# S5 block: first half's D·fx term moved from TensorE to VectorE, Sin table warmed early, ScalarE and VectorE instruction order revised around the first scan

A Trainium2 kernel in raw Bass, reviewed for correctness before it was run.

## The reference

~~~python
import numpy as np
import jax
import jax.numpy as jnp
def _softmax(x, axis=-1):
    return jax.nn.softmax(x, axis=axis)
def _gelu(x):
    return jax.nn.gelu(x, approximate=True)
def _silu(x):
    return jax.nn.silu(x)
def _sigmoid(x):
    return jax.nn.sigmoid(x)
def _layernorm(x, axis=-1, eps=1e-05):
    m = jnp.mean(x, axis=axis, keepdims=True)
    v = jnp.var(x, axis=axis, keepdims=True)
    return (x - m) / jnp.sqrt(v + eps)
def _scatter_add(tgt, idx, src, axis=0):
    return tgt.at[idx].add(src)
def _segment_sum(src, seg, n):
    return jax.ops.segment_sum(src, seg, n)
kernel_name = 'mk_conv_preact_d1_conv_nchw384_r4_08fc31'
def setup_inputs(seed: int=0):
    np.random.seed(seed)
    _w = jnp.asarray
    def _rec_inputs():
        import jax
        import jax.numpy as jnp
        _gk = jax.random.key(seed)
        x = -0.0002221 + 1 * jax.random.normal(jax.random.fold_in(_gk, 1), (16, 96, 16, 16), jnp.float32)
        return x
    x = _rec_inputs()
    def _L0_conv_setup():
        import jax, jax.numpy as jnp
        import numpy as np
        BANDLIMIT = 0.5
        STEP_SCALE = 1.0
        LN_EPS = 1e-05
        def _layernorm(x, g, b):
            mu = jnp.mean(x, axis=-1, keepdims=True)
            xc = x - mu
            inv = jax.lax.rsqrt(jnp.mean(xc * xc, axis=-1, keepdims=True) + LN_EPS)
            return xc * inv * g + b
        key = jax.random.key(seed)
        ks = jax.random.split(key, 12)
        B, C, H, W = (16, 96, 16, 16)
        P = 48
        x = jax.random.normal(ks[0], (B, C, H, W), dtype=jnp.float32)
        ln1_g = 1.0 + 0.1 * jax.random.normal(ks[1], (C,), dtype=jnp.float32)
        ln1_b = 0.1 * jax.random.normal(ks[2], (C,), dtype=jnp.float32)
        lam_re = -(0.3 + jax.random.uniform(ks[3], (P,), dtype=jnp.float32))
        lam_im = jnp.pi * jnp.arange(P, dtype=jnp.float32)
        Lambda = jnp.stack([lam_re, lam_im], axis=-1)
        Bmat = jax.random.normal(ks[4], (P, C, 2), dtype=jnp.float32) / np.sqrt(C)
        Cmat = jax.random.normal(ks[5], (C, P, 2), dtype=jnp.float32) / np.sqrt(P)
        D = jax.random.normal(ks[6], (C,), dtype=jnp.float32)
        log_step = jax.random.uniform(ks[7], (P,), dtype=jnp.float32, minval=float(np.log(0.001)), maxval=float(np.log(0.1)))
        ln2_g = 1.0 + 0.1 * jax.random.normal(ks[8], (C,), dtype=jnp.float32)
        ln2_b = 0.1 * jax.random.normal(ks[9], (C,), dtype=jnp.float32)
        W_enc = jax.random.normal(ks[10], (2 * C, C), dtype=jnp.float32) / np.sqrt(C)
        W_dec = jax.random.normal(ks[11], (C, C), dtype=jnp.float32) / np.sqrt(C)
        return {'x': x, 'ln1_g': ln1_g, 'ln1_b': ln1_b, 'Lambda': Lambda, 'Bmat': Bmat, 'Cmat': Cmat, 'D': D, 'log_step': log_step, 'ln2_g': ln2_g, 'ln2_b': ln2_b, 'W_enc': W_enc, 'W_dec': W_dec}
    _L0_conv_all = _L0_conv_setup()
    _L0_conv_in = {k: v for k, v in _L0_conv_all.items() if k in ('ln1_g', 'ln1_b', 'Lambda', 'Bmat', 'Cmat', 'D', 'log_step', 'ln2_g', 'ln2_b', 'W_enc', 'W_dec')}
    del _L0_conv_all
    return {'x': x, 'L0_conv_ln1_g': _L0_conv_in['ln1_g'], 'L0_conv_ln1_b': _L0_conv_in['ln1_b'], 'L0_conv_Lambda': _L0_conv_in['Lambda'], 'L0_conv_Bmat': _L0_conv_in['Bmat'], 'L0_conv_Cmat': _L0_conv_in['Cmat'], 'L0_conv_D': _L0_conv_in['D'], 'L0_conv_log_step': _L0_conv_in['log_step'], 'L0_conv_ln2_g': _L0_conv_in['ln2_g'], 'L0_conv_ln2_b': _L0_conv_in['ln2_b'], 'L0_conv_W_enc': _L0_conv_in['W_enc'], 'L0_conv_W_dec': _L0_conv_in['W_dec']}
def reference(x, L0_conv_ln1_g, L0_conv_ln1_b, L0_conv_Lambda, L0_conv_Bmat, L0_conv_Cmat, L0_conv_D, L0_conv_log_step, L0_conv_ln2_g, L0_conv_ln2_b, L0_conv_W_enc, L0_conv_W_dec):
    import jax
    import jax.numpy as jnp
    def _L0_conv_ref(x, ln1_g, ln1_b, Lambda, Bmat, Cmat, D, log_step, ln2_g, ln2_b, W_enc, W_dec):
        import jax, jax.numpy as jnp
        import numpy as np
        BANDLIMIT = 0.5
        STEP_SCALE = 1.0
        LN_EPS = 1e-05
        def _layernorm(x, g, b):
            mu = jnp.mean(x, axis=-1, keepdims=True)
            xc = x - mu
            inv = jax.lax.rsqrt(jnp.mean(xc * xc, axis=-1, keepdims=True) + LN_EPS)
            return xc * inv * g + b
        Bsz, C, H, W = x.shape
        u = x.reshape(Bsz, C, H * W).transpose(0, 2, 1)
        fx = _layernorm(u, ln1_g, ln1_b)
        res = fx
        lam = Lambda[..., 0] + 1j * Lambda[..., 1]
        Bc = Bmat[..., 0] + 1j * Bmat[..., 1]
        Cc = Cmat[..., 0] + 1j * Cmat[..., 1]
        step = STEP_SCALE * jnp.exp(log_step)
        freqs = step / STEP_SCALE * jnp.abs(Lambda[..., 1]) / (2.0 * jnp.pi)
        mask = (freqs < BANDLIMIT * 0.5).astype(Cc.dtype)
        Cc = Cc * mask
        lam_bar = jnp.exp(lam * step)
        B_bar = ((lam_bar - 1.0) / lam)[:, None] * Bc
        Bu = jnp.einsum('ph,blh->blp', B_bar, fx.astype(B_bar.dtype))
        lam_el = jnp.broadcast_to(lam_bar, Bu.shape)
        def binop(a, b):
            return (a[0] * b[0], b[0] * a[1] + b[1])
        _, xs = jax.lax.associative_scan(binop, (lam_el, Bu), axis=1)
        y = 2.0 * jnp.real(jnp.einsum('hp,blp->blh', Cc, xs)) + D * fx
        y = jax.nn.gelu(y, approximate=False) + res
        fy = _layernorm(y, ln2_g, ln2_b)
        z = fy @ W_enc.T
        z1, z2 = jnp.split(z, 2, axis=-1)
        z = z1 * jax.nn.gelu(z2, approximate=False)
        y = z @ W_dec.T + fy
        return y.transpose(0, 2, 1).reshape(Bsz, C, H, W)
    def _gn(v, G=32, eps=1e-05):
        B_, C_, H_, W_ = v.shape
        g = v.reshape(B_, G, C_ // G, H_, W_)
        m = jnp.mean(g, axis=(2, 3, 4), keepdims=True)
        s = jnp.var(g, axis=(2, 3, 4), keepdims=True)
        return ((g - m) / jnp.sqrt(s + eps)).reshape(v.shape)
    def _ln_c(v, eps=1e-06):
        m = jnp.mean(v, axis=1, keepdims=True)
        s = jnp.var(v, axis=1, keepdims=True)
        return (v - m) / jnp.sqrt(s + eps)
    def _ln_t(v, eps=1e-05):
        m = jnp.mean(v, axis=-1, keepdims=True)
        s = jnp.var(v, axis=-1, keepdims=True)
        return (v - m) / jnp.sqrt(s + eps)
    def _to_tokens(v):
        B_, C_, H_, W_ = v.shape
        return v.reshape(B_, C_, H_ * W_).transpose(0, 2, 1)
    def _from_tokens(t, like):
        B_, C_, H_, W_ = like.shape
        return t.transpose(0, 2, 1).reshape(B_, C_, H_, W_)
    x = x + _L0_conv_ref(_gn(x), L0_conv_ln1_g, L0_conv_ln1_b, L0_conv_Lambda, L0_conv_Bmat, L0_conv_Cmat, L0_conv_D, L0_conv_log_step, L0_conv_ln2_g, L0_conv_ln2_b, L0_conv_W_enc, L0_conv_W_dec)
    return x
_drawn_inputs = setup_inputs
def setup_inputs(seed=0):
    import zlib
    import numpy as np
    out = dict(_drawn_inputs(seed))
    spreads = {}
    factors = {}
    for name, (base, spread) in spreads.items():
        noise = np.random.default_rng([zlib.crc32(name.encode()), seed]).standard_normal(out[name].shape)
        drawn = base * np.exp(spread * noise) if base else spread * noise
        out[name] = jnp.asarray(drawn.astype(out[name].dtype))
    for name, factor in factors.items():
        out[name] = (out[name] * factor).astype(out[name].dtype)
    return out
~~~

## The kernel before

This version passed the check below.

Parts that the change does not touch are left out, as marked.

~~~python
from contextlib import ExitStack
import concourse.bass as bass
from concourse import mybir
import numpy as np
ALU = mybir.AluOpType
ACT = mybir.ActivationFunctionType
F32 = mybir.dt.float32
BF16 = mybir.dt.bfloat16
I32 = mybir.dt.int32
B, C, L = 16, 96, 256
P2 = 96
T = 8
NA = L // T
HB = B // 2
HC = HB * L
RC = HB * NA
TILE = 512
NT = HC // TILE
RT = TILE // RC
CH = 128
NCH = HC // CH
QROW = 8
QSTRIP = 32
LOADS = ((0, 2), (2, 4), (4, 8), (8, 12), (12, 16))
WARM = (12, 1, 4, 2, 2)
WARM_N = 256
GROUP = 3
NGRP = GROUP * L
FIRST_PM = 2
GN_EPS = 1e-5
LN_EPS = 1e-5
POWERS = list(range(T + 1)) + [2 * T, 4 * T, 8 * T, 16 * T]
NK = len(POWERS)
K16 = POWERS.index(2 * T)
NX = 6
NDBL = 4
TWO_PI_HI = 6.28125
TWO_PI_MID = 0.0019340515136718750
TWO_PI_LO = 2 * np.pi - TWO_PI_HI - TWO_PI_MID
PI_BELOW = 3.1415925
ROUND = 1.5 * 2.0 ** 23
RSQRT_SEED = float(0x5F1FFFF9)
RSQRT_SCALE = 64.0 / 9.0
(LR, LI, LS, RHO, NRHO, G1, B1, DD, G2, B2, KV) = range(11)
NS = KV + NK
(M_NM, M_GD, M_GV, M_P, M_ID, M_SW, M_B, M_BS, M_C, M_CS, M_B1, M_WD, M_WE) = [96 * i for i in range(13)]
M_Z = M_WE + 192
ZW = QROW - 1 + QSTRIP
NM = M_Z + ZW
N_EARLY = M_SW
def s5_block(nc, x, small, mats, mask_in, out):
    ctx = ExitStack()
    with ctx:
        def sb(name, shape, dt=F32):
            return ctx.enter_context(nc.sbuf_tensor(name, shape, dt))
        def sem(name):
            return ctx.enter_context(nc.semaphore(name))
        xs = sb("xs", [C, B, L])
        gl = sb("gl", [C, 2, HC])
        xc = sb("xc", [C, 2, HC])
        sq = sb("sq", [C, 2, HC])
        fx = sb("fx", [C + 1, 2, HC])
        w = sb("w", [P2, 2, HC])
        y2 = sb("y2", [C, 2, HC])
        fy = sb("fy", [C, 2, HC])
        res = sb("res", [C, 2, HC])
        Z = sb("Z", [P2, 2, HB, NA])
        zz, gz, ost = w, y2, sq
        sm = sb("sm", [96, NS])
        mt = sb("mt", [96, NM])
        rotC = sb("rotC", [96, T, 96])
        rotS = sb("rotS", [96, T, 96])
        rotX = sb("rotX", [96, 2, NX, 96])
        bst = sb("bst", [96, C + 1])
        bt1 = sb("bt1", [96, C])
        um = sb("um", [C + 1, T, 96])
        yl = sb("yl", [96, 2, T, 96])
        dm = sb("dm", [96, 96])
        wm = sb("wm", [96, WARM_N])
        pm = sb("pm", [96, B, 96])
        bcm = sb("bcm", [128, NCH, 96], BF16)
        cmask = sb("cmask", [128, NCH + 2])
        vecs = sb("vecs", [96, 3])
        db = sb("db", [96, 1])
        tb = sb("tb", [96, 20, NK])
        sc = sb("sc", [96, 21])
        st = sb("st", [C, B, 6])
        gn = sb("gn", [C, 2, 7, HB])
        (G_VAR, G_T, G_U, G_MINUS, G_SCALE, G_SHIFT, G_BIAS) = range(7)
        gdev = sb("gdev", [C, 2, HB, 2])
        rs = sb("rs", [128, 2, 4, CH])
        upper = sb("upper", [128, 2, CH], BF16)
        parts = sb("parts", [128, 2, CH], BF16)
        ps = ctx.enter_context(nc.psum_tensor("ps", [128, 8, TILE], F32))
        in_small, in_early, in_mats, in_mask = sem("in_small"), sem("in_early"), sem("in_mats"), sem("in_mask")
        in_x = [sem(f"in_x{k}") for k in range(len(LOADS))]
        norm_steps = sem("norm_steps")
        par_steps = sem("par_steps")
        pool_chain = sem("pool_chain")
        wm_ready = sem("wm_ready")
        angles_ready = sem("angles_ready")
        sines_ready = sem("sines_ready")
# ... lines 103 to 124 left out
        bias_ready = sem("bias_ready")
        pm_ready = sem("pm_ready")
        centered = [sem("centered1"), sem("centered2")]
        squared = [sem("squared1"), sem("squared2")]
        taken = [sem("taken1"), sem("taken2")]
        variance = [sem("variance1"), sem("variance2")]
        var_read = sem("var_read")
        inv_ready = [sem("inv_ready1"), sem("inv_ready2")]
        inv_bcast = [sem("inv_bcast1"), sem("inv_bcast2")]
        fx_ready = sem("fx_ready")
        fy_ready = sem("fy_ready")
        u_done = sem("u_done")
        w_first = sem("w_first")
        w_local = [sem("w_local_a"), sem("w_local_b")]
        z_sum = sem("z_sum")
        z_seed = sem("z_seed")
        z_ready = sem("z_ready")
        y_done = sem("y_done")
        gl_ready = sem("gl_ready")
        y2_pool = sem("y2_pool")
        y2_vec = sem("y2_vec")
        enc_done = sem("enc_done")
        gz_ready = sem("gz_ready")
        zz_ready = sem("zz_ready")
        dec_done = sem("dec_done")
        res_ready = sem("res_ready")
        out_ready = sem("out_ready")
        stored = sem("stored")
        def bank(H, i):
            return ps[:, 4 * H + i, :]
        def cols(t, H, i, p=96):
            return t[0:p, H, TILE * i:TILE * (i + 1)]
        def rcols(t, H, b, p=96):
            return t[0:p, H, RC * b:RC * (b + 1)]
        def pair(t, j):
            return t.rearrange("c (b x) -> c b x", b=RT)[:, :, CH // RT * j:CH // RT * (j + 1)]
        def s(c, n=1):
            return sm[:, c:c + n]
# ... lines 163 to 174 left out
        ZD = {(0, 0): (0, 0), (0, 1): (0, 2), (0, 2): (0, 1), (0, 3): (0, 3)} | {(1, i): (1, i) for i in range(NT)}
        block = ctx.enter_context(nc.Block())
        @block.sync
        def _(sp):
# ... lines 179 to 184 left out
            for n in range(2 * NT):
                H, i = divmod(n, NT)
                sp.wait_ge(out_ready, n + 1)
                sp.dma_start(out[:, 2 * n:2 * n + 2, :],
                             cols(ost, H, i).rearrange("c (n l) -> c n l", l=L)).then_inc(stored, 16)
            sp.wait_ge(stored, 16 * 2 * NT)
        @block.gpsimd
        def _(pool):
# ... lines 193 to 196 left out
            def settle():
                pool.wait_ge(pool_chain, n[0])
            nc.gpsimd.memset(fx[96:97, :, :], 1.0).then_inc(ones_ready, 1)
            nc.gpsimd.memset(Z[:, :, :, 0:1], 0.0).then_inc(ones_ready, 1)
            def tt(o, a, b, op):
# ... lines 202 to 207 left out
            pool.wait_ge(in_small, 16)
            nc.gpsimd.tensor_tensor(db[:, :], s(DD), s(B1), ALU.mult).then_inc(db_ready, 1)
            pool.wait_ge(in_early, 16)
            nc.gpsimd.tensor_scalar(dm[:, :], m(M_ID), s(DD), None, ALU.mult).then_inc(dm_ready, 1)
            pool.wait_ge(angle_unit_ready, 1)
            ts(tbl(ANG), s(KV, NK), scol(TH), None, ALU.mult)
# ... lines 214 to 259 left out
            def second_input(H):
                yv = y2[:, H, :].rearrange("c (m b) -> c b m", b=T)
                for i in (0, 2):
                    pool.wait_ge(gl_ready, NT * H + i + 1)
                    nc.gpsimd.tensor_tensor(
                        yv[:, RT * i:RT * (i + 1), :], cols(gl, H, i).rearrange("c (b m) -> c b m", b=RT),
                        cols(fx, H, i).rearrange("c (b m) -> c b m", b=RT), ALU.add).then_inc(y2_pool, 1)
            def residual(H):
                for i in range(NT):
                    pool.wait_ge(fy_ready, NT * H + i + 1)
                    nc.gpsimd.tensor_tensor(
                        cols(res, H, i), cols(fy, H, i),
                        xs[:, HB * H + 2 * i:HB * H + 2 * i + 2, :].rearrange("c n l -> c (n l)"),
                        ALU.add).then_inc(res_ready, 1)
            combine(yl, M_C, tbl(CU, T), M_CS, tbl(SU, T), T).then_inc(yl_ready, 1)
            combine(rotX, M_ID, tbl(XCO, NX), M_SW, tbl(XSI, NX), NX).then_inc(rotx_ready, 1)
            pool.wait_ge(yl_ready, 1)
            nc.gpsimd.tensor_tensor(yl[:, 1], yl[:, 0], tbl(RK, T).unsqueeze(2).broadcast_to([96, T, 96]),
                                    ALU.mult).then_inc(yl_ready, 1)
            for H in range(2):
                second_input(H)
                if H:
                    residual(0)
            residual(1)
        @block.scalar
        def _(act):
            act.dma_start(sm[:, :], small).then_inc(in_small, 16)
            act.dma_start(cmask[:, :], mask_in).then_inc(in_mask, 16)
            act.wait_ge(in_mask, 16)
            nc.scalar.activation(bcm[:, :, :], cmask[:, 0:NCH].unsqueeze(2).broadcast_to([128, NCH, 96]),
                                 ACT.Copy).then_inc(bcm_ready, 1)
            def sines():
                act.wait_ge(angles_ready, 1)
                nc.scalar.activation(tbl(SIN), tbl(RED), ACT.Sin).then_inc(sines_ready, 1)
                nc.scalar.activation(tbl(SH), tbl(RED), ACT.Sin, scale=0.5).then_inc(sines_ready, 1)
            def scale_centering(n):
                act.wait_ge(gn_shift, 1)
                nc.scalar.activation(pm[:, n, :], m(M_P), ACT.Copy,
                                     scale=gn[:, 0, G_SCALE, n:n + 1]).then_inc(pm_act, 1)
            def rotations():
                act.wait_ge(in_mats, 16)
                act.wait_ge(cos_ready, 2)
                for b in range(T):
                    nc.scalar.activation(rotC[:, b, :], m(M_ID), ACT.Copy, scale=tbl(COS, 1, b)).then_inc(rot_ready, 1)
            def group_bias(H):
                act.wait_ge(bias_done, H + 1)
                nc.scalar.activation(gn[:, H, G_BIAS, 0:HB], bank(1, 2 * H + 1)[0:96, 2 * HB:3 * HB],
                                     ACT.Copy).then_inc(bias_ready, 1)
            def evacuate_batch(H, n, t, func, ready):
                act.wait_ge(centered[0], HB * H + 2 * (n // 2) + 2)
                if n == 0:
                    act.wait_ge(bias_ready, H + 1)
                nc.scalar.activation(
                    t[:, H, :].rearrange("c (b n a) -> c n b a", b=T, n=HB)[:, n],
                    bank(H, n // 2)[0:96, L * (n % 2):L * (n % 2 + 1)].rearrange("c (a b) -> c b a", b=T),
                    func, bias=gn[:, H, G_BIAS, n:n + 1]).then_inc(ready, 1)
            def centered_values(H, first, last):
                for n in range(first, last):
                    evacuate_batch(H, n, xc, ACT.Identity, taken[0])
# ... lines 319 to 321 left out
            def evacuate(H):
                act.wait_ge(vecs_ready, 1)
                for i in range(NT):
                    act.wait_ge(centered[1], NT * H + i + 1)
                    nc.scalar.activation(cols(sq, H, i), bank(H, i)[0:96, :], ACT.Square,
                                         bias=vecs[:, 2:3]).then_inc(squared[1], 1)
                    nc.scalar.activation(cols(xc, H, i), bank(H, i)[0:96, :], ACT.Identity,
                                         bias=vecs[:, 2:3]).then_inc(taken[1], 1)
            def first_state(H):
                act.wait_ge(u_done, NT * H + 1)
                nc.scalar.activation(rcols(w, H, 0), bank(H, 0)[0:96, 0:RC], ACT.Copy).then_inc(w_first, 1)
            def seed(H):
                act.wait_ge(z_sum, (1 + NDBL) * H + 1)
                nc.scalar.activation(
                    Z[:, H, :, 1:], bank(H, NT - 1)[0:96, 0:RC].rearrange("p (n a) -> p n a", a=NA)[:, :, 1:],
                    ACT.Copy).then_inc(z_seed, 1)
            def gelu_y(H):
                act.wait_ge(db_ready, 1)
                for i in range(NT):
                    act.wait_ge(y_done, NT * H + i + 1)
                    nc.scalar.activation(cols(gl, H, i), bank(H, i)[0:96, :], ACT.Gelu,
                                         bias=db[:, 0:1]).then_inc(gl_ready, 1)
            def gelu_z(H, i):
                act.wait_ge(enc_done, NT * H + i + 1)
                nc.scalar.activation(cols(gz, H, i), bank(*Z2[H, i])[0:96, :], ACT.Gelu,
                                     bias=vecs[:, 1:2]).then_inc(gz_ready, 1)
            for n in range(FIRST_PM, HB):
                scale_centering(n)
            sines()
            group_bias(0)
            squares(0, 0, 2)
            centered_values(0, 0, 2)
            squares(0, 2, HB)
            centered_values(0, 2, HB)
            act.wait_ge(vecs_done, 1)
            nc.scalar.activation(vecs[:, :], bank(1, 1)[0:96, 0:3], ACT.Copy).then_inc(vecs_ready, 1)
            rotations()
            group_bias(1)
            squares(1, 0, 2)
            centered_values(1, 0, 2)
            squares(1, 2, 4)
            act.wait_ge(umat_done, 1)
            nc.scalar.activation(um[:, 0:5, :], bank(0, 2)[0:97, 0:480].rearrange("c (b j) -> c b j", j=96),
                                 ACT.Copy).then_inc(um_ready, 1)
            nc.scalar.activation(um[:, 5:8, :], bank(0, 3)[0:97, 0:288].rearrange("c (b j) -> c b j", j=96),
                                 ACT.Copy).then_inc(um_ready, 1)
            squares(1, 4, HB)
            centered_values(1, 2, HB)
            act.wait_ge(ones_ready, 2)
            first_state(0)
            seed(0)
            first_state(1)
            gelu_y(0)
            seed(1)
            evacuate(0)
            gelu_y(1)
            gelu_z(0, 0)
            evacuate(1)
            for i in range(1, NT):
                gelu_z(0, i)
            for i in range(NT):
                gelu_z(1, i)
        @block.tensor
        def _(pe):
            def mm(o, lhsT, rhs, start=True, stop=True):
                return nc.tensor.matmul(o, lhsT, rhs, start=start, stop=stop)
            def group_mean(H):
                pe.wait_ge(gn_stats, HB * (H + 1))
                mm(bank(1, 2 * H)[0:96, 0:2 * HB].rearrange("c (n e) -> c n e", e=2), m(M_NM),
                   st[:, HB * H:HB * (H + 1), 1:5:3]).then_inc(gn_mean, 1)
            def group_variance(H):
                var = bank(1, 2 * H + 1)[0:96, 0:2 * HB].rearrange("c (n e) -> c n e", e=2)
                mm(var, m(M_GV), st[:, HB * H:HB * (H + 1), 2:6:3], stop=False)
                pe.wait_ge(gn_dev, H + 1)
                mm(var, m(M_GD), gdev[:, H], start=False).then_inc(gn_var, 1)
            def group_bias(H):
                pe.wait_ge(gn_shift, H + 1)
                mm(bank(1, 2 * H + 1)[0:96, 2 * HB:3 * HB], m(M_P), gn[:, H, G_SHIFT, 0:HB]).then_inc(bias_done, 1)
            def warm_up(count, free):
                for _ in range(count):
                    mm(free[0:96, 0:WARM_N], wm[:, 0:96], wm[:, :])
            def center_batch(H, n):
                if H:
                    pe.wait_ge(pm_ready, FIRST_PM + n + 1)
                elif n < FIRST_PM:
                    pe.wait_ge(pm_ready, n + 1)
                else:
                    pe.wait_ge(pm_act, n - FIRST_PM + 1)
                mm(bank(H, n // 2)[0:96, L * (n % 2):L * (n % 2 + 1)], pm[:, HB * H + n, :],
                   xs[:, HB * H + n, :]).then_inc(centered[0], 1)
            def center(H, i):
                mm(bank(H, i)[0:96, :], m(M_P), cols(y2, H, i)).then_inc(centered[1], 1)
            def variances(k, H, i):
                if i == 0:
                    pe.wait_ge(taken[k], NT * H + 1 if k else HB * H + 2)
                pe.wait_ge(squared[k], NT * H + i + 1 if k else HB * H + 2 * (i + 1))
                for g in range(NT):
                    tokens = cols(sq, H, i)[:, CH * g:CH * (g + 1)] if k else pair(cols(sq, H, g), i)
                    strip = bank(H, 0)[QSTRIP * g:QSTRIP * (g + 1), 0:CH]
                    last = mm(strip if k else strip.rearrange("c (b x) -> c b x", b=RT),
                              m(M_Z + QROW - 1 - i, QSTRIP), tokens, start=(i == 0), stop=(i == NT - 1))
                if i == NT - 1:
                    last.then_inc(variance[k], 1)
            def broadcast(k, H, between=None):
                pe.wait_ge(inv_ready[k], H + 1)
                for i in range(NT):
                    if k == 0:
                        pe.wait_ge(taken[0], HB * H + 2 * (i + 1))
                        if H == 0 and i == 2:
                            between()
                        if H == 0 and i >= 2:
                            pe.wait_ge(um_ready, i - 1)
                    else:
                        pe.wait_ge(taken[1], NT * H + i + 1)
                    for j in range(NT):
                        if k == 0:
                            last = mm(pair(bank(H, i)[0:96, :], j), bcm[:, NT * j + i, :],
                                      parts[:, H, :].rearrange("c (b x) -> c b x", b=RT))
                        else:
                            last = mm(bank(H, i)[0:96, CH * j:CH * (j + 1)], bcm[:, NT * i + j, :], parts[:, H, :])
                    last.then_inc(inv_bcast[k], 1)
            def inputs(H, i):
                pe.wait_ge(fx_ready, NT * H + i + 1)
                for j in range(RT):
                    b = RT * i + j
                    last = mm(bank(H, i)[0:96, RC * j:RC * (j + 1)], um[:, b, :], rcols(fx, H, b, 97))
                last.then_inc(u_done, 1)
            def seed_sum(H):
                pe.wait_ge(w_local[H], T - 1)
                pe.wait_ge(rotx_ready, 1)
                w7 = rcols(w, H, T - 1).rearrange("p (n a) -> p n a", a=NA)
                o = bank(H, NT - 1)[0:96, 0:RC].rearrange("p (n a) -> p n a", a=NA)
                mm(o[:, :, 1:], rotX[:, 0, 0, :], w7[:, :, 0:NA - 1], stop=False)
                mm(o[:, :, 2:], rotX[:, 0, 1, :], w7[:, :, 0:NA - 2], start=False).then_inc(z_sum, 1)
            def doubling(H, k):
                d = 2 ** (k + 1)
                pe.wait_ge(z_seed, H + 1)
                if k:
                    pe.wait_ge(z_ready, NDBL * H + k)
                o = bank(H, NT - 1)[0:96, 0:RC].rearrange("p (n a) -> p n a", a=NA)
                mm(o[:, :, d:], rotX[:, 0, 2 + k, :], Z[:, H, :, 0:NA - d]).then_inc(z_sum, 1)
            def direct(H, i):
                if i < NT - 1:
                    pe.wait_ge(w_local[H], RT * (i + 1) - 1)
                else:
                    pe.wait_ge(z_ready, NDBL * (H + 1))
                mm(bank(H, i)[0:96, :], dm[:, :], cols(fx, H, i), stop=False)
            def local_outputs(H, i):
                for j in range(RT):
                    b = RT * i + j
                    if b:
                        pe.wait_ge(w_local[H], b)
                    mm(bank(H, i)[0:96, RC * j:RC * (j + 1)], yl[:, 0, b, :], rcols(w, H, b),
                       start=False, stop=False)
            def carried_outputs(H, i):
                pe.wait_ge(z_ready, NDBL * (H + 1))
                for j in range(RT):
                    last = mm(bank(H, i)[0:96, RC * j:RC * (j + 1)], yl[:, 1, RT * i + j, :],
                              Z[:, H].rearrange("p n a -> p (n a)"), start=False, stop=(j == RT - 1))
                last.then_inc(y_done, 1)
            def encode(H, i):
                if H == 0:
                    pe.wait_ge(fy_ready, (2, 4, 4, 4)[i])
                    if i == 2:
                        pe.wait_ge(taken[1], NT + 3)
                    if i == 3:
                        pe.wait_ge(taken[1], 2 * NT)
                        pe.wait_ge(var_read, 4)
                else:
                    pe.wait_ge(fy_ready, NT + i + 1)
                    pe.wait_ge(out_ready, (1, 2, 3, 4)[i])
                mm(bank(*Z1[H, i])[0:96, :], m(M_WE), cols(fy, H, i))
                mm(bank(*Z2[H, i])[0:96, :], m(M_WE + 96), cols(fy, H, i)).then_inc(enc_done, 1)
            def decode(H, i):
                pe.wait_ge(zz_ready, NT * H + i + 1)
                mm(bank(*ZD[H, i])[0:96, :], m(M_WD), cols(zz, H, i)).then_inc(dec_done, 1)
            pe.wait_ge(wm_ready, 1)
            warm_up(WARM[0], bank(0, 3))
            pe.wait_ge(in_early, 16)
# ... lines 501 to 529 left out
            for part, first, last in ((2, 0, 5), (3, 5, 8)):
                o = bank(0, part)[0:97, 0:96 * (last - first)]
                mm(o, bst[:, :], rotS[:, first:last, :], stop=False)
                last_mm = mm(o, bst[:, :], rotC[:, first:last, :], start=False)
            last_mm.then_inc(umat_done, 1)
            pe.wait_ge(bcm_ready, 1)
            broadcast(0, 0, lambda: (center_batch(1, 4), center_batch(1, 5)))
            pe.wait_ge(bias_ready, 2)
            center_batch(1, 6)
            center_batch(1, 7)
            variances(0, 1, 0)
            variances(0, 1, 1)
            pe.wait_ge(ones_ready, 1)
            for i in range(NT):
                if i < 2:
                    variances(0, 1, i + 2)
                inputs(0, i)
            pe.wait_ge(dm_ready, 1)
            pe.wait_ge(yl_ready, 1)
            for i in range(NT - 1):
                direct(0, i)
                local_outputs(0, i)
            seed_sum(0)
            broadcast(0, 1)
            for i in range(NT):
                inputs(1, i)
                doubling(0, i)
            direct(0, NT - 1)
            local_outputs(0, NT - 1)
            pe.wait_ge(yl_ready, 2)
            for i in range(NT):
                carried_outputs(0, i)
            seed_sum(1)
            for i in range(NT - 1):
                direct(1, i)
                local_outputs(1, i)
            pe.wait_ge(y2_pool, 2)
            pe.wait_ge(y2_vec, 2)
            for i in range(NT):
                center(0, i)
                doubling(1, i)
            for i in range(NT):
                variances(1, 0, i)
            direct(1, NT - 1)
            local_outputs(1, NT - 1)
            for i in range(NT):
# ... lines 576 to 601 left out
        def _(dve):
            def stt(o, a, sca, b, op0, op1):
                return nc.vector.scalar_tensor_tensor(out=o, in0=a, scalar=sca, in1=b, op0=op0, op1=op1)
            def scaled(o, a, s1, s2, op0, op1=None):
# ... lines 606 to 608 left out
            class Steps:
# ... lines 610 to 614 left out
                def settle(self):
                    dve.wait_ge(self.done, self.count)
                def next_stt(self, *a):
                    self.settle()
# ... lines 619 to 626 left out
            def statistics(H, q):
                for k, (first, _) in enumerate(LOADS):
                    if first == HB * H + q:
                        dve.wait_ge(in_x[k], 16)
                nc.vector.bn_stats(st[:, HB * H + q, :], xs[:, HB * H + q, :]).then_inc(gn_stats, 1)
            def inverse_root(y, v, t, u, between=lambda j: None):
                norm.next_ts(y.bitcast(I32), v.bitcast(I32), -0.5, RSQRT_SEED, ALU.mult, ALU.add)
                between(0)
# ... lines 635 to 646 left out
                norm.next_stt(y, u, 5.0, y, ALU.add, ALU.mult)
            def group_norm(H, between=lambda j: None, after=lambda: None):
                var, t, u, minus, scale, shift = [gn[:, H, k, 0:HB] for k in
                                                (G_VAR, G_T, G_U, G_MINUS, G_SCALE, G_SHIFT)]
                dev = gdev[:, H]
                dve.wait_ge(gn_mean, H + 1)
                share = bank(1, 2 * H)[0:96, 0:2 * HB].rearrange("c (n e) -> c n e", e=2)
                norm.add(nc.vector.reduce_sum(minus, share, axis=mybir.AxisListType.X))
# ... lines 655 to 660 left out
                after()
                dve.wait_ge(gn_var, H + 1)
                share = bank(1, 2 * H + 1)[0:96, 0:2 * HB].rearrange("c (n e) -> c n e", e=2)
                norm.add(nc.vector.reduce_sum(u, share, axis=mybir.AxisListType.X))
# ... lines 665 to 670 left out
            def scale_centering(H, n):
                nc.vector.tensor_scalar(pm[:, HB * H + n, :], m(M_P), gn[:, H, G_SCALE, n:n + 1], None,
                                        ALU.mult).then_inc(pm_ready, 1)
            def inverse_sigma(k, H, between=lambda j: None):
                y, v, t, u = [rs[:, H, j, :] for j in range(4)]
                dve.wait_ge(variance[k], H + 1)
                scaled(v, bank(H, 0)[:, 0:CH], RSQRT_SCALE / C, RSQRT_SCALE * LN_EPS,
                       ALU.mult, ALU.add).then_inc(var_read, 1)
                dve.wait_ge(var_read, 2 * k + H + 1)
                between(-1)
                inverse_root(y, v, t, u, between)
                between(7)
                norm.next_ts(upper[:, H, :], y, 1.0, None, ALU.mult)
                between(8)
                dve.wait_ge(in_mask, 16)
                norm.next_stt(t, upper[:, H, :], cmask[:, NCH:NCH + 1], y, ALU.mult, ALU.add)
                between(9)
                norm.next_ts(upper[:, H, :], t, 1.0, None, ALU.mult)
                between(10)
                norm.settle()
                stt(parts[:, H, :], upper[:, H, :], cmask[:, NCH + 1:NCH + 2], t,
                    ALU.mult, ALU.add).then_inc(inv_ready[k], 1)
                between(11)
            def scale_tile(k, H, i, dst, gain, ready):
                dve.wait_ge(inv_bcast[k], NT * H + i + 1)
                stt(cols(dst, H, i), cols(xc, H, i), gain, bank(H, i)[0:96, :],
                    ALU.mult, ALU.mult).then_inc(ready, 1)
            def scan(H, b):
                dve.wait_ge(u_done, NT * H + b // RT + 1)
                if b == 1:
                    dve.wait_ge(w_first, H + 1)
                else:
                    dve.wait_ge(w_local[H], b - 1)
                stt(rcols(w, H, b), rcols(w, H, b - 1), tbl(RK, 1, 1),
                    bank(H, b // RT)[0:96, RC * (b % RT):RC * (b % RT + 1)],
                    ALU.mult, ALU.add).then_inc(w_local[H], 1)
            def doubled(H, k):
                d = 2 ** (k + 1)
                dve.wait_ge(z_sum, (1 + NDBL) * H + k + 2)
                o = bank(H, NT - 1)[0:96, 0:RC].rearrange("p (n a) -> p n a", a=NA)
                zd = Z[:, H, :, d:]
                nc.vector.tensor_tensor(zd, zd, o[:, :, d:], ALU.add).then_inc(z_ready, 1)
            def gate(H, i):
                dve.wait_ge(gz_ready, NT * H + i + 1)
                stt(cols(zz, H, i), bank(*Z1[H, i])[0:96, :], vecs[:, 0:1], cols(gz, H, i),
                    ALU.add, ALU.mult).then_inc(zz_ready, 1)
            def finish(H, i):
                dve.wait_ge(dec_done, NT * H + i + 1)
                dve.wait_ge(res_ready, NT * H + i + 1)
                stt(cols(ost, H, i), bank(*ZD[H, i])[0:96, :], s(B2), cols(res, H, i),
                    ALU.add, ALU.add).then_inc(out_ready, 1)
            def step_chain():
                par.next_stt(scol(REC), s(LS), -1.0, s(LS), ALU.mult, ALU.max)
                par.add(nc.vector.tensor_tensor(scol(T2), s(LR), s(LR), ALU.mult))
                yield
                par.next_ts(scol(Y1), scol(REC), 1 / 128, -80 / 128, ALU.mult, ALU.max)
                par.add(stt(scol(DEN), s(LI), s(LI), scol(T2), ALU.mult, ALU.add))
                yield
                par.next_ts(scol(EXP), scol(Y1), 1 / 120, None, ALU.mult)
                par.add(nc.vector.reciprocal(scol(DEN), scol(DEN)))
                yield
# ... lines 732 to 742 left out
                par.add(nc.vector.reciprocal(scol(REC1), scol(EXP1)))
                par.add(stt(scol(ABSI), s(LI), -1.0, s(LI), ALU.mult, ALU.max))
                yield
                par.next_tt(scol(T4), scol(REC1), scol(NEG), ALU.mult)
# ... lines 747 to 767 left out
                yield
                dve.wait_ge(sines_ready, 2)
                dve.wait_ge(decay_ready, 1)
                par.add(nc.vector.tensor_tensor(tbl(RSIN), tbl(RK), tbl(SIN), ALU.mult))
                yield
                dve.wait_ge(cos_ready, 2)
                par.add(nc.vector.tensor_tensor(scol(T1), tbl(EXM, 1, 1), tbl(COS, 1, 1), ALU.mult))
                yield
# ... lines 776 to 778 left out
                par.next_tt(scol(T4), scol(T1), s(LI), ALU.mult)
                par.add(stt(scol(CRE), scol(T1), s(LR), scol(T3), ALU.mult, ALU.add))
                yield
                par.next_stt(scol(CIM), tbl(RSIN, 1, 1), s(LR), scol(T4), ALU.mult, ALU.subtract)
# ... lines 783 to 785 left out
                yield
                dve.wait_ge(in_mats, 16)
                par.next_ts(bt1[:, :], m(M_BS), scol(CIM), None, ALU.mult)
                yield
# ... lines 790 to 797 left out
            def step_chain_on(count):
                for _ in range(count):
                    next(steps, None)
            nc.vector.memset(wm[:, :], 1.0).then_inc(wm_ready, 1)
            dve.wait_ge(in_small, 16)
            step_chain_on(6)
            for q in range(HB):
                statistics(0, q)
                step_chain_on(1)
            dve.wait_ge(in_early, 16)
            statistics(1, 0)
            group_norm(0, lambda j: step_chain_on(1), lambda: (statistics(1, 1), statistics(1, 2)))
            for n in range(FIRST_PM):
                scale_centering(0, n)
            for q in range(3, HB):
                statistics(1, q)
                step_chain_on(1)
            group_norm(1, lambda j: step_chain_on(1), lambda: step_chain_on(2))
            for n in range(3):
                scale_centering(1, n)
            dve.wait_ge(in_mats, 16)
            dve.wait_ge(cos_ready, 2)
            nc.vector.tensor_tensor(rotS[:, :, :], m(M_SW).unsqueeze(1).broadcast_to([96, T, 96]),
                                    tbl(NSS, T).unsqueeze(2).broadcast_to([96, T, 96]),
                                    ALU.mult).then_inc(rot_ready, 1)
            inverse_sigma(0, 0, lambda j: scale_centering(1, j + 4) if j < 0 else step_chain_on(1))
            for n in range(4, HB):
                scale_centering(1, n)
            for _ in steps:
                pass
            def second_input(H, i):
                dve.wait_ge(gl_ready, NT * H + i + 1)
                yv = y2[:, H, :].rearrange("c (m b) -> c b m", b=T)
                nc.vector.tensor_tensor(
                    yv[:, RT * i:RT * (i + 1), :], cols(gl, H, i).rearrange("c (b m) -> c b m", b=RT),
                    cols(fx, H, i).rearrange("c (b m) -> c b m", b=RT), ALU.add).then_inc(y2_vec, 1)
            for i in range(NT):
                scale_tile(0, 0, i, fx, s(G1), fx_ready)
            scan(0, 1)
            scan(0, 2)
            inverse_sigma(0, 1, lambda j: scan(0, j + 3) if 0 <= j < T - 3 else None)
            scale_tile(0, 1, 0, fx, s(G1), fx_ready)
            for i in range(NT):
                if i < NT - 1:
                    scale_tile(0, 1, i + 1, fx, s(G1), fx_ready)
                doubled(0, i)
            for b in range(1, T):
                scan(1, b)
            second_input(0, 1)
            second_input(0, 3)
            for k in range(NDBL):
                doubled(1, k)
            inverse_sigma(1, 0)
            second_input(1, 1)
            for i in range(NT):
                if i == 2:
                    second_input(1, 3)
                scale_tile(1, 0, i, fy, s(G2), fy_ready)
            dve.wait_ge(vecs_ready, 1)
            gate(0, 0)
            gate(0, 1)
            inverse_sigma(1, 1, lambda j: gate(0, 2) if j == 7 else None)
            gate(0, 3)
            finish(0, 0)
            finish(0, 1)
            scale_tile(1, 1, 0, fy, s(G2), fy_ready)
            finish(0, 2)
# ... lines 865 to 878 left out
def constants():
# ... lines 880 to 886 left out
    for row in range(128):
        strip, third, line = row // QSTRIP, row % QSTRIP // QROW, row % QROW
        if third < 3 and line < NT:
            mask[row, NT * line + strip] = 1.0
        mask[row, NCH] = -1.0 if third else 0.0
        mask[row, NCH + 1] = -1.0 if third > 1 else 0.0
    return (-groups / np.float32(2 * GROUP), groups * np.float32(L / 2 / NGRP), groups / np.float32(NGRP),
            eye - np.float32(1.0 / C), eye, swap, z, rho, mask)
def kernel(x, L0_conv_ln1_g, L0_conv_ln1_b, L0_conv_Lambda, L0_conv_Bmat, L0_conv_Cmat, L0_conv_D,
# ... lines 896 to 903 left out
    powers = np.tile(np.array(POWERS, np.float32), (96, 1))
# ... lines 905 to 911 left out
    mats = np.concatenate([minus_mean, means_weight, var_weight, center, eye, swap, b_own, b_swapped, c_own, c_swapped,
                           np.tile(b1, (96, 1)), wd.T, we.T, z], 1)
# ... lines 914 to 920 left out
    aps = {k: nc.dram_tensor(k, a.shape, mybir.dt.from_np(a.dtype), kind="ExternalInput").ap()
           for k, a in arrays.items()}
    out = nc.dram_tensor("out_dram", (B, C, L), F32, kind="ExternalOutput").ap()
# ... lines 924 to 928 left out
~~~

## The change

The change takes work off the critical path of the first batch half. The `dm` matmuls for half 0 are dropped: the first local-output matmul in each bank now opens the accumulation, and VectorE adds `D * fx` while it moves y from PSUM into `gl`. ScalarE then applies Gelu to `gl` in place. A dummy Sin loads the activation table early. The first state copy is issued before the remaining centred values of half 1, so that all seven scans of half 0 can start sooner and run back to back.

~~~diff
--- before.py
+++ after.py
@@ -76,8 +76,9 @@
         um = sb("um", [C + 1, T, 96])
         yl = sb("yl", [96, 2, T, 96])
         dm = sb("dm", [96, 96])
         wm = sb("wm", [96, WARM_N])
+        sn = sb("sn", [96, 1])
         pm = sb("pm", [96, B, 96])
         bcm = sb("bcm", [128, NCH, 96], BF16)
         cmask = sb("cmask", [128, NCH + 2])
         vecs = sb("vecs", [96, 3])
@@ -139,8 +140,9 @@
         z_sum = sem("z_sum")
         z_seed = sem("z_seed")
         z_ready = sem("z_ready")
         y_done = sem("y_done")
+        y_direct = sem("y_direct")
         gl_ready = sem("gl_ready")
         y2_pool = sem("y2_pool")
         y2_vec = sem("y2_vec")
         enc_done = sem("enc_done")
@@ -284,8 +286,10 @@
         @block.scalar
         def _(act):
             act.dma_start(sm[:, :], small).then_inc(in_small, 16)
             act.dma_start(cmask[:, :], mask_in).then_inc(in_mask, 16)
+            act.wait_ge(wm_ready, 1)
+            nc.scalar.activation(sn[:, :], wm[:, 0:1], ACT.Sin)
             act.wait_ge(in_mask, 16)
             nc.scalar.activation(bcm[:, :, :], cmask[:, 0:NCH].unsqueeze(2).broadcast_to([128, NCH, 96]),
                                  ACT.Copy).then_inc(bcm_ready, 1)
             def sines():
@@ -337,10 +341,13 @@
                     ACT.Copy).then_inc(z_seed, 1)
             def gelu_y(H):
                 act.wait_ge(db_ready, 1)
                 for i in range(NT):
-                    act.wait_ge(y_done, NT * H + i + 1)
-                    nc.scalar.activation(cols(gl, H, i), bank(H, i)[0:96, :], ACT.Gelu,
+                    if H:
+                        act.wait_ge(y_done, NT + i + 1)
+                    else:
+                        act.wait_ge(y_direct, i + 1)
+                    nc.scalar.activation(cols(gl, H, i), bank(H, i)[0:96, :] if H else cols(gl, H, i), ACT.Gelu,
                                          bias=db[:, 0:1]).then_inc(gl_ready, 1)
             def gelu_z(H, i):
                 act.wait_ge(enc_done, NT * H + i + 1)
                 nc.scalar.activation(cols(gz, H, i), bank(*Z2[H, i])[0:96, :], ACT.Gelu,
@@ -365,11 +372,11 @@
                                  ACT.Copy).then_inc(um_ready, 1)
             nc.scalar.activation(um[:, 5:8, :], bank(0, 3)[0:97, 0:288].rearrange("c (b j) -> c b j", j=96),
                                  ACT.Copy).then_inc(um_ready, 1)
             squares(1, 4, HB)
-            centered_values(1, 2, HB)
             act.wait_ge(ones_ready, 2)
             first_state(0)
+            centered_values(1, 2, HB)
             seed(0)
             first_state(1)
             gelu_y(0)
             seed(1)
@@ -471,9 +478,9 @@
                     b = RT * i + j
                     if b:
                         pe.wait_ge(w_local[H], b)
                     mm(bank(H, i)[0:96, RC * j:RC * (j + 1)], yl[:, 0, b, :], rcols(w, H, b),
-                       start=False, stop=False)
+                       start=(H == 0 and j == 0), stop=False)
             def carried_outputs(H, i):
                 pe.wait_ge(z_ready, NDBL * (H + 1))
                 for j in range(RT):
                     last = mm(bank(H, i)[0:96, RC * j:RC * (j + 1)], yl[:, 1, RT * i + j, :],
@@ -546,16 +553,16 @@
                 inputs(0, i)
             pe.wait_ge(dm_ready, 1)
             pe.wait_ge(yl_ready, 1)
             for i in range(NT - 1):
-                direct(0, i)
+                pe.wait_ge(w_local[0], RT * (i + 1) - 1)
                 local_outputs(0, i)
             seed_sum(0)
             broadcast(0, 1)
             for i in range(NT):
                 inputs(1, i)
                 doubling(0, i)
-            direct(0, NT - 1)
+            pe.wait_ge(z_ready, NDBL)
             local_outputs(0, NT - 1)
             pe.wait_ge(yl_ready, 2)
             for i in range(NT):
                 carried_outputs(0, i)
@@ -709,8 +716,12 @@
                 dve.wait_ge(z_sum, (1 + NDBL) * H + k + 2)
                 o = bank(H, NT - 1)[0:96, 0:RC].rearrange("p (n a) -> p n a", a=NA)
                 zd = Z[:, H, :, d:]
                 nc.vector.tensor_tensor(zd, zd, o[:, :, d:], ALU.add).then_inc(z_ready, 1)
+            def direct_term(i):
+                dve.wait_ge(y_done, i + 1)
+                stt(cols(gl, 0, i), cols(fx, 0, i), s(DD), bank(0, i)[0:96, :],
+                    ALU.mult, ALU.add).then_inc(y_direct, 1)
             def gate(H, i):
                 dve.wait_ge(gz_ready, NT * H + i + 1)
                 stt(cols(zz, H, i), bank(*Z1[H, i])[0:96, :], vecs[:, 0:1], cols(gz, H, i),
                     ALU.add, ALU.mult).then_inc(zz_ready, 1)
@@ -832,18 +843,21 @@
                     yv[:, RT * i:RT * (i + 1), :], cols(gl, H, i).rearrange("c (b m) -> c b m", b=RT),
                     cols(fx, H, i).rearrange("c (b m) -> c b m", b=RT), ALU.add).then_inc(y2_vec, 1)
             for i in range(NT):
                 scale_tile(0, 0, i, fx, s(G1), fx_ready)
-            scan(0, 1)
-            scan(0, 2)
-            inverse_sigma(0, 1, lambda j: scan(0, j + 3) if 0 <= j < T - 3 else None)
+            for b in range(1, T):
+                scan(0, b)
+            inverse_sigma(0, 1)
             scale_tile(0, 1, 0, fx, s(G1), fx_ready)
             for i in range(NT):
                 if i < NT - 1:
                     scale_tile(0, 1, i + 1, fx, s(G1), fx_ready)
                 doubled(0, i)
             for b in range(1, T):
                 scan(1, b)
+                if b % 2 and b > 1:
+                    direct_term(b // 2 - 1)
+            direct_term(NT - 1)
             second_input(0, 1)
             second_input(0, 3)
             for k in range(NDBL):
                 doubled(1, k)
~~~

## The check

The check is the build for the chip, then a run in the instruction-level simulator with its race detector on. The run must end, and the outputs must be finite and agree with the reference within bounds. The ways it can end:

A. it passes
B. a data race: two accesses to the same memory (SBUF, PSUM or DRAM) that nothing orders, a PSUM bank conflict among them
C. a semaphore race: a wait that different increments can meet, or an increment or clear that is not ordered with a wait and can change what the wait sees
D. deadlock or hang: instructions wait on each other for ever, whether the build finds the cycle, the simulator stops, or the run times out
E. NaN or inf turns up in an output or on the way
F. wrong values: finite, but they differ from the reference by more than the check allows
G. a read of memory that was never written or still holds another tile's data, or an access out of bounds
H. the build refuses the kernel: no space, an operand or instruction that the hardware rules do not allow, or a check of the builder such as low-precision accumulation
I. the chip stops the program with an error

## The review, before the run

**`xc` of half 1, least trusted.** `evacuate_batch` writes batch n through `"c (b n a) -> c n b a"` at `[:, n]`. The column is therefore `256*b + 32*n + a`. A tile `cols(xc, 1, i)` is 512 columns: b = 2i and 2i+1, for all eight batches. `scale_tile(0, 1, i, ...)` reads that whole tile, so it needs all eight writes of half 1, which means `taken[0]` = 16.

The only cross-engine wait in `scale_tile` is `dve.wait_ge(inv_bcast[k], NT * H + i + 1)`, which is 5 for i = 0. TensorE raises it after `pe.wait_ge(taken[0], HB * H + 2 * (i + 1))`, which is only 10. That wait protects PSUM bank (1, i), which does hold just two batches. It does not cover the `xc` tile.

The old order closed this gap indirectly. ScalarE ran `centered_values(1, 2, HB)` and then `first_state(0)`, and VectorE's `scan(0, 1)` waits `w_first`. By ScalarE's FIFO order, every `xc` write came before the scans and so before `scale_tile(0, 1, 0)`.

Now `first_state(0)` comes first, so `w_first` says nothing about batches 2 to 7. Other possible paths:
- `inv_ready[0]` >= 2 goes back to `squared[0]` = 16. `squares(1, 4, HB)` still precedes `first_state(0)`, so this gives no edge.
- `seed_sum(0)` waits on `w_local` and `rotx_ready`, and neither follows the moved evacuations.
- `z_seed` does follow them, but TensorE first waits on it in `doubling(0, 0)`, after the whole of `broadcast(0, 1)`. VectorE sees it only in `doubled(0, 0)`.

So `scale_tile(0, 1, 0)` reads batches 2 to 7 with nothing ordering it after ScalarE's writes. `scale_tile(0, 1, 1)` has the same gap for batches 4 to 7. From i = 2 on, `doubled(0, 0)` closes it.

By time the values are probably right. Six short activations run against seven dependent scans and a whole `inverse_sigma`. A wrong result is therefore unlikely, but a detector that follows semaphores should report the pair. Half 0 is safe because `rotations()` follows its evacuations and TensorE needs them for `umat_done`.

**PSUM accumulation, half 0.** `start=(H == 0 and j == 0)` clears the written bits of the whole bank. The j = 1 matmul with start False then overwrites columns 256:512, and `carried_outputs` adds to both halves. This matches the zero region in the Trainium skill's "PSUM — Partial Sum Buffer". No other start lands in banks (0, 0..2) in between. In bank (0, 3) the doublings finish before `pe.wait_ge(z_ready, NDBL)`.

**u read before overwrite.** `pe.wait_ge(w_local[0], RT * (i + 1) - 1)` gives 1, 3, 5, so both u columns of bank i have been read. For b = 0, `scan(0, 1)` has waited `w_first`. Safe.

**`direct_term`.** `y_done` i+1 orders it after the last carried matmul. `fx` comes back to VectorE through TensorE, so the same-engine read is ordered. Its layout matches the bank, and `s(DD)` gives the value `dm` gave. Safe.

**`gl` in place.** VectorE writes, `y_direct` i+1 releases ScalarE, and `gl_ready` releases the readers. `y_direct` reaches 4. For half 1, `y_done` 5 to 8 is unchanged. Safe.

**Bank (0, i) reuse by `center(0, i)`.** `y2_vec` >= 2 follows `gl_ready` 4, which follows all four direct terms. Safe.

**Deadlock.** `direct_term(0)`, after `scan(1, 3)`, needs the carried outputs of half 0. Of VectorE's instructions, those need none later than `doubled(0, 3)`, which is already issued. TensorE reaches `inputs(0, 0)` without the moved evacuations, since `taken[0]` 10 and `squared[0]` 14 come earlier. No cycle.

**Dummy Sin.** `wm` is set before `wm_ready`, the input is 1.0, and nothing reads `sn`. `sn` itself holds 4 bytes per partition. Safe.

Chances: A 0.17, B 0.73, C 0.01, D 0.02, E 0.01, F 0.03, G 0.01, H 0.01, I 0.01.

Forecast: B.

## The result

The version failed with a data race.

~~~text
RaceCondition: Single-core race (core 0)
READ(xc) without proper synchronization with prior op WRITE(xc) which is Activation instruction #53, but this READ is only synchronized with Activation instructions through #52.
Prior Instruction I-267 : ACT Activation wait:S[centered1]>=12 out=[dt.float32@xc_set+2112:[[4096, 96], [256, 8], [1, 32]]] in=[dt.float32@ps_set+2560:[[4096, 96], [1, 8], [8, 32]], dt.float32@gn_set+106:[[112, 96], [1, 1]], 1, 0] func=ActivationFunctionType.Identity  update:S[taken1]++1
Current Instruction I-1063 : DVE TensorScalarPtr wait:S[inv_bcast1]>=5 out=[dt.float32@fx_set+2048:[[4096, 96], [1, 512]]] in=[dt.float32@xc_set+2048:[[4096, 96], [1, 512]], dt.float32@sm_set+5:[[23, 96], [1, 1]], dt.float32@ps_set+2048:[[4096, 96], [1, 512]]] op0=AluOpType.mult reverse0=False op1=AluOpType.mult reverse1=False apply_transpose=False is_tensor_scalar_addr=False is_scalar_tensor_tensor=True is_tensor_tensor_scan=False negate_second_output=False  update:S[fx_ready]++1
~~~

## The repair

A later version passed the same check. Against the failing version:

~~~diff
--- before.py
+++ after.py
@@ -841,18 +841,19 @@
                 yv = y2[:, H, :].rearrange("c (m b) -> c b m", b=T)
                 nc.vector.tensor_tensor(
                     yv[:, RT * i:RT * (i + 1), :], cols(gl, H, i).rearrange("c (b m) -> c b m", b=RT),
                     cols(fx, H, i).rearrange("c (b m) -> c b m", b=RT), ALU.add).then_inc(y2_vec, 1)
             for i in range(NT):
                 scale_tile(0, 0, i, fx, s(G1), fx_ready)
             for b in range(1, T):
                 scan(0, b)
             inverse_sigma(0, 1)
+            dve.wait_ge(taken[0], 2 * HB)
             scale_tile(0, 1, 0, fx, s(G1), fx_ready)
             for i in range(NT):
                 if i < NT - 1:
                     scale_tile(0, 1, i + 1, fx, s(G1), fx_ready)
                 doubled(0, i)
             for b in range(1, T):
                 scan(1, b)
                 if b % 2 and b > 1:
                     direct_term(b // 2 - 1)
~~~

## Why

**The fault.** ScalarE writes `xc` batch by batch, and VectorE reads it in 512-column tiles. `evacuate_batch` stores through `rearrange("c (b n a) -> c n b a", b=T, n=HB)[:, n]`, so batch n lands at columns `256*b + 32*n + a`. Every tile `cols(xc, 1, i)` therefore holds a piece of all eight batches. It is complete only when `taken[0]` is 16.

The change swapped two steps on ScalarE. Before it, the order was `centered_values(1, 2, HB)`, then `first_state(0)`. After it, the order is `first_state(0)`, then `centered_values(1, 2, HB)`.

In the old order, `scan(0, 1)` waits `w_first`, which `first_state(0)` raises. All `xc` writes of half 1 made by `centered_values` stood earlier in ScalarE's queue. VectorE runs the scans before `scale_tile(0, 1, 0, ...)`, so the reads came after the writes. No line stated that dependency; it came along with `w_first`.

In the new order `w_first` covers only batches 0 and 1 of half 1. The wait inside `scale_tile` is `inv_bcast[k]` >= 5. TensorE raises that value after `pe.wait_ge(taken[0], HB * H + 2 * (i + 1))`, which is 10 for H = 1, i = 0. That wait matches PSUM bank (1, 0), which holds two batches, and not the `xc` tile, which holds eight.

**The message, matched to the code.**
- The write goes to `xc_set+2112` with steps `[256, 8], [1, 32]`. 2112 is 2048 + 32·2, so H = 1 and n = 2.
- Its wait is `centered1` >= 12, which is 8 + 2·(2 // 2) + 2.
- Its bias is at `gn_set+106`, which is 56 + 6·8 + 2.
- The read covers `xc_set+2048`, 512 columns, with `inv_bcast1` >= 5. That is `scale_tile(0, 1, 0, fx, s(G1), fx_ready)`.
- The two overlap at columns 64..95 and 320..351 of half 1.
- "only synchronized with Activation instructions through #52" fits. Batch 2 is the first evacuation after `first_state(0)`, whose semaphore is the last ScalarE event that VectorE has seen.

**The repair.** Its single added line is `dve.wait_ge(taken[0], 2 * HB)`, placed before `scale_tile(0, 1, 0, ...)`. Only `evacuate_batch`, through `centered_values`, raises `taken[0]` in the code shown. Eight batches in each of two halves make 16, so the value 16 means that every write of `xc` in this phase has completed. VectorE issues in order, so the same wait also covers tiles 1 to 3.

This is a cure: a real completion edge from producer to reader, on the semaphore that counts these writes. It also keeps the early `first_state(0)` that the change wanted. The diff has no other changed line.

The repaired version keeps the rest of the change as it was: `direct_term`, the in-place Gelu, the new `start` flag, the dropped `direct` for half 0, and the dummy Sin. It passed, so none of these caused the failure.

**Not settled.** One report is printed. Tile 1 has the same gap for batches 4 to 7 by the code, but no run reports it. Nothing shows whether VectorE would have read old bytes in simulated time, or what the outputs would have been.

## On a chip

It could do harm: the engines run independently and meet only at semaphores, as the Trainium skill's "Trainium Architecture — The Big Picture" states, so if ScalarE fell behind, `fx` of half 1 would be formed from old bytes in `xc`, with no error expected. Between `first_state(0)` and the read stand seven chained scans and an `inverse_sigma` on VectorE, against six activations on ScalarE, so the order may usually hold by luck. No chip run is shown.

## The review in hindsight

The forecast was right, and the review named the read that the tool reported and, among batches 2 to 7, its write. The step that decided it was comparing the footprint of the writer with that of the reader. From `"c (b n a) -> c n b a"` it derived `256*b + 32*n + a`, so a tile needs `taken[0]` = 16, while the path through `inv_bcast` guarantees only 10. It then asked what had closed this gap before the change, found `w_first` with ScalarE's program order, and checked `inv_ready`, `seed_sum` and `z_seed` as substitutes.

One step was right but not marked as resting on lines not printed: half 0 is called safe because "TensorE needs them for `umat_done`". The matmuls that read `rotC` are printed, but the wait on `rot_ready` is not, so that step rests on lines left out and should have been marked so. The repaired version passed, which agrees with the conclusion.

The remark that a wrong result is "unlikely" was an estimate from instruction counts, and no run tests it.

## What to carry to other kernels

When an instruction that raises a semaphore is moved ahead of others on its engine, list every reader of what those others write and every later writer of what they read or write, and check that each still has an edge. Here a ScalarE semaphore vouched for the ScalarE instructions issued before it, and a reorder withdraws that without touching any wait. Where a buffer is written in one layout and read in another, count how many producer steps one read covers: a wait sized for a PSUM bank of two batches does not cover an SBUF tile that mixes eight. The direct remedy is a wait in the reader on the producer's own count, as in the repair.
